# A change to a kernel

A Trainium2 kernel in raw Bass. Each change is traced through the code before it is run; then its result is given, and at the end why.

## The inputs

From the reference program:

~~~python
kernel_name = 'mk_adaln_d2_jaxref_r8_4b4669'
~~~

The reference program's inputs, by name, type and shape:

~~~text
L0_attn_x: float32 [16, 256, 128]
L0_attn_w_q: float32 [128, 1024]
L0_attn_w_kv: float32 [128, 1024]
L0_attn_w_o: float32 [1024, 128]
L0_attn_k_weights: float32 [1, 16, 1, 64]
L0_ffn_norm_weight: float32 [128]
L0_ffn_router_w: float32 [8, 128]
L0_ffn_router_b: float32 [8]
L0_ffn_fc1_w: float32 [8, 512, 128]
L0_ffn_fc1_b: float32 [8, 512]
L0_ffn_fc2_w: float32 [8, 128, 512]
L0_ffn_fc2_b: float32 [8, 128]
L0_c: float32 [16, 128]
L0_wmod: float32 [128, 768]
L1_attn_Wq: float32 [8, 16, 128, 64]
L1_attn_bq: float32 [8, 16, 64]
L1_attn_Wk: float32 [8, 16, 128, 64]
L1_attn_bk: float32 [8, 16, 64]
L1_attn_Wv: float32 [8, 16, 128, 64]
L1_attn_bv: float32 [8, 16, 64]
L1_attn_Wo: float32 [8, 1024, 128]
L1_attn_bo: float32 [8, 128]
L1_attn_ln1_s: float32 [8, 128]
L1_attn_ln1_b: float32 [8, 128]
L1_attn_W1: float32 [8, 128, 512]
L1_attn_b1: float32 [8, 512]
L1_attn_W2: float32 [8, 512, 128]
L1_attn_b2: float32 [8, 128]
L1_attn_ln2_s: float32 [8, 128]
L1_attn_ln2_b: float32 [8, 128]
L1_ffn_Wg: float32 [128, 8]
L1_ffn_We: float32 [8, 128, 128]
L1_ffn_be: float32 [8, 128]
L1_c: float32 [16, 128]
L1_wmod: float32 [128, 768]
~~~

## The kernel

This version passes the check below. Parts that the changes do not touch are left out, as marked.

~~~python
from contextlib import ExitStack
import numpy as np
import concourse.bass as bass
from concourse import mybir
F32 = mybir.dt.float32
F32R = mybir.dt.float32r
BF16 = mybir.dt.bfloat16
I32 = mybir.dt.int32
U32 = mybir.dt.uint32
ALU = mybir.AluOpType
ACT = mybir.ActivationFunctionType
AX = mybir.AxisListType
P = 128
BATCH, SEQ, D = 16, 256, 128
TOKENS = BATCH * SEQ
TILES = TOKENS // P
HEADS, VAL = 16, 64
CH = HEADS * VAL
NC = CH // P
LAYERS = 8
# ... lines 21 to 23 left out
CAP = TOKENS // EXPERTS
MASKED = -1.0e6
MOD_EPS = 1e-5
SA, CA, GA, SB, CB, GB = range(6)
# ... lines 28 to 50 left out
def setup_phase(nc, sem, d, g):
    with ExitStack() as ctx:
        sb = lambda n, s, t=F32: ctx.enter_context(nc.sbuf_tensor(n, s, t))
# ... lines 54 to 77 left out
        def _(pool):
# ... lines 79 to 85 left out
            pool.affine_select(out=g["mask"][:], in_=g["mask"][:], compare_op=ALU.is_ge, fill=MASKED,
                               base=0, pattern=[[-1, P]], channel_multiplier=1).then_inc(made, 1)
            pool.wait_ge(made, 2)
            pool.tensor_copy(g["ident_b"][:], g["ident"][:]).then_inc(made, 1)
            pool.wait_ge(made, 3)
        @block.scalar
        def _(act):
            act.wait_ge(small_in, 48)
            act.activation(cond_e[:], cond[:], ACT.Exp, scale=-1.0).then_inc(exp_done, 1)
            act.wait_ge(exp_done, 1)
        @block.vector
        def _(dve):
# ... lines 98 to 100 left out
            dve.reciprocal(cond_e[:], cond_s[:]).then_inc(silu, 1)
            dve.wait_ge(silu, 2)
            dve.tensor_tensor(cond_s[:], cond[:], cond_e[:], ALU.mult).then_inc(silu, 1)
            dve.tensor_scalar(g["kw"][:], g["kw"][:], 1.0, float(D) ** -0.5, ALU.add, ALU.mult).then_inc(kw_step, 1)
# ... lines 105 to 107 left out
            mod = g["mod"]
            dve.tensor_copy(mod[:], mod_ps[:]).then_inc(mod_step, 1)
            dve.wait_ge(mod_step, 1)
            scales, gates = mod[:, :, CA:CB + 1:3, :], mod[:, :, GA:GB + 1:3, :]
            dve.tensor_scalar(scales, scales, 1.0, None, ALU.add).then_inc(mod_step, 1)
            dve.tensor_scalar(sign[:], gates, 0.0, 2.0, ALU.is_ge, ALU.mult).then_inc(mod_step, 1)
            dve.scalar_tensor_tensor(size[:], gates, -1.0, gates, ALU.mult, ALU.max).then_inc(mod_step, 1)
# ... lines 115 to 117 left out
            dve.scalar_tensor_tensor(gates, size[:], 0.25, sign[:], ALU.max, ALU.mult).then_inc(mod_step, 1)
# ... lines 119 to 121 left out
        def _(pe):
            pe.wait_ge(made, 1)
            pe.wait_ge(silu, 3)
            for k in range(2):
                pe.transpose(ct_ps[:, k, :], cond_s[:, k, :], g["ident"][0:BATCH, 0:BATCH]).then_inc(ct_filled, 1)
            pe.wait_ge(ct_copied, 1)
            pe.wait_ge(wmod_in, 32)
            for k in range(2):
                for j in range(6):
                    last = pe.matmul(mod_ps[:, k, j, :], wmod[:, k, j * D:(j + 1) * D], cond_t[:, k, :],
                                     start=True, stop=True)
            last.then_inc(mod_filled, 1)
def causal_attention_phase(nc, sem, d, g):
    with ExitStack() as ctx:
# ... lines 136 to 141 stand in the diff
        w_o = sb("a_w_o", [P, NC, D])
        stats = sb("a_stats", [P, QT, 6])
        moments = sb("a_moments", [P, QT, 2])
        carrier = sb("a_carrier", [P, 1])
        var_eps = sb("a_var_eps", [P, QT, 1])
# ... lines 147 to 179 stand in the diff
            sp.dma_start(w_raw[:, 0, :], d["w_q"]).then_inc(w_in, 16)
            sp.dma_start(w_raw[:, 1, :], d["w_kv"]).then_inc(w_in, 16)
            sp.dma_start(w_o[:], d["w_o"]).then_inc(w_in, 16)
# ... lines 183 to 189 stand in the diff
                pool.wait_ge(c["rstd_step"], b + 2)
                pool.tensor_tensor(rstd[:], var_eps[:], g["neghalf"][:, 0:QT].unsqueeze(2), ALU.pow).then_inc(c["rstd_ready"], 1)
        @block.scalar
        def _(act):
# ... lines 194 to 480 stand in the diff
        ps = lambda n, s: ctx.enter_context(nc.psum_tensor(n, s, F32))
        GT = 4
        TURNS = TILES // GT
        router_w = sb("r_w", [P, EXPERTS])
        router_b = sb("r_b", [P, EXPERTS])
        stats = sb("r_stats", [P, TILES, 6])
        moments = sb("r_moments", [P, TILES, 2])
        var_eps = sb("r_var_eps", [P, TILES])
        rstd = sb("r_rstd", [P, TILES])
        xn = sb("r_xn", [P, 2, GT, D])
        h_t = sb("r_h_t", [P, 2, GT * P])
        square = sb("r_square", [P, GT, D])
# ... lines 493 to 497 left out
        turned_x = [ps(f"r_turned_x{i}", [P, GT * P]) for i in range(2)]
        turned_h = [ps(f"r_turned_h{i}", [P, GT, D]) for i in range(2)]
        logits_ps = ps("r_logits_ps", [P, GT, EXPERTS])
        w_in, b_in, w_ready, bn_done, stats_ready, var_ready, rstd_ready = (
            sem("r_" + n) for n in "w_in b_in w_ready bn_done stats_ready var_ready rstd_ready".split())
        names = "xn_ready x_turned h_ready logits_filled h_turned squared ms_ready rms_ready hn_ready scaled_ready logits_ready".split()
# ... lines 504 to 507 left out
        def _(sp):
            start_counters(sp, [*c.values(), *hn_stored])
            sp.dma_start(router_w[:], d["router_w"]).then_inc(w_in, 16)
            sp.dma_start(g["norm_w"][:], d["norm_w"]).then_inc(w_in, 16)
            sp.dma_start(router_b[:], d["router_b"].partition_broadcast(P)).then_inc(b_in, 16)
            with sp.Fori(0, TURNS // 2) as m:
                for s in range(2):
                    n = 2 * m + s
                    sp.wait_ge(c["hn_ready"], GT * n + GT + 1)
                    sp.dma_start(g["tokens_dram"][bass.ds(n * GT * P, GT * P), :].rearrange("(t p) d -> p t d", p=P), hn[:, s, :, :])\
# ... lines 518 to 521 left out
        def _(pool):
            tile_rstd(pool, g, moments, var_eps, rstd, stats_ready, var_ready, rstd_ready)
            with pool.Fori(0, TURNS) as n:
# ... lines 525 to 530 left out
        def _(act):
            def modulate(n, s):
                act.wait_ge(c["x_turned"], n + 2)
                for k in range(2):
                    cols = slice(k * SEQ, (k + 1) * SEQ)
                    act.activation(h_t[:, s, cols], turned_x[s][:, cols], ACT.Identity, bias=g["mod"][:, 0, SB, bass.ds(2 * n + k, 1)],
                                   scale=g["mod"][:, 0, CB, bass.ds(2 * n + k, 1)]).then_inc(c["h_ready"], 1)
            def turn(n, s, more):
# ... lines 539 to 544 left out
                for i in range(GT):
                    act.activation(square[:, i, :], turned_h[s][:, i, :], ACT.Square, scale=float(D) ** -0.5,
                                   accum_out=mean_sq[:, i, :]).then_inc(c["squared"], 1)
# ... lines 548 to 550 left out
        def _(dve):
# ... lines 552 to 554 left out
            def normalise(n, s):
                for i in range(GT):
                    dve.tensor_scalar(xn[:, s, i, :], g["x"][:, bass.ds(n * GT + i, 1), :], moments[:, bass.ds(n * GT + i, 1), 0:1],
                                      rstd[:, bass.ds(n * GT + i, 1)], ALU.subtract, ALU.mult).then_inc(c["xn_ready"], 1)
            def turn(n, s, more):
# ... lines 560 to 576 left out
        def _(pe):
            def turn_x(n, s):
                pe.wait_ge(c["xn_ready"], GT * n + GT + 1)
                for i in range(GT):
                    last = pe.transpose(turned_x[s][:, i * P:(i + 1) * P], xn[:, s, i, :], g["ident"][:])
                last.then_inc(c["x_turned"], 1)
            def turn(n, s, more):
# ... lines 584 to 598 left out
def select_phase(nc, sem, d, g):
    with ExitStack() as ctx:
        sb = lambda n, s, t=F32: ctx.enter_context(nc.sbuf_tensor(n, s, t))
        ps = lambda n, s: ctx.enter_context(nc.psum_tensor(n, s, F32))
        ET = [P, EXPERTS, TILES]
        QB = CAP // P
        VALS = 5
# ... lines 606 to 609 left out
        ones = sb("s_ones", [P, P], BF16)
        before = sb("s_before", [P, P], BF16)
# ... lines 612 to 632 left out
        values = sb("s_values", [P, EXPERTS * TILES, QB, VALS], BF16)
# ... lines 634 to 645 left out
        step, prefixed, hot_ready, slotted, split_step = (sem("s_" + n) for n in "step prefixed hot_ready slotted split_step".split())
# ... lines 647 to 802 left out
def experts_phase(nc, sem, d, g):
    with ExitStack() as ctx:
        sb = lambda n, s, t=F32: ctx.enter_context(nc.sbuf_tensor(n, s, t))
        ps = lambda n, s: ctx.enter_context(nc.psum_tensor(n, s, F32))
        QB = CAP // P
        zeros = sb("e_zeros", [P, 8, D])
        bias = sb("e_bias", [LAYERS, 2 * CH])
# ... lines 810 to 825 left out
        turned = [ps(f"e_turned{i}", [P, CAP]) for i in range(2)]
# ... lines 827 to 924 left out
        def _(pe):
# ... lines 926 to 934 left out
            for e in range(EXPERTS + 1):
                if e < EXPERTS:
# ... lines 937 to 941 left out
                    for j in range(NF):
                        if e:
                            pe.wait_ge(c["h_ready"], NF * (e - 1) + j + 1)
                        cols = slice(j * P, (j + 1) * P)
# ... lines 946 to 959 left out
def combine_phase(nc, sem, d, g):
    with ExitStack() as ctx:
        sb = lambda n, s, t=F32: ctx.enter_context(nc.sbuf_tensor(n, s, t))
# ... lines 963 to 966 left out
        ones = sb("c_ones", [P, P])
        gate = [ctx.enter_context(nc.psum_tensor(f"c_gate{i}", [P, 4, D], F32)) for i in range(QX)]
        loaded = [sem(f"c_loaded{q}") for q in range(QX)]
        ones_made, diag_ready, gate_filled, term_ready, x_added = (
            sem("c_" + n) for n in "ones_made diag_ready gate_filled term_ready x_added".split())
# ... lines 972 to 1004 left out
        sb = lambda n, s, t=F32: ctx.enter_context(nc.sbuf_tensor(n, s, t))
        ps = lambda n, s: ctx.enter_context(nc.psum_tensor(n, s, F32))
# ... lines 1007 to 1009 left out
        moments = sb("n_moments", [P, TILES, 2])
        var_eps = sb("n_var_eps", [P, TILES])
        rstd = sb("n_rstd", [P, TILES])
        xn = sb("n_xn", [P, 2, GT, D])
        turned_x = [ps(f"n_turned_x{i}", [P, GT * P]) for i in range(2)]
        xn_ready, x_turned, state_t_ready = (sem("n_" + n) for n in "xn_ready x_turned state_t_ready".split())
        bn_done, stats_ready, var_ready, rstd_ready = (
            sem("n_" + n) for n in "bn_done stats_ready var_ready rstd_ready".split())
# ... lines 1018 to 1052 left out
def stack_phase(nc, sem, d, g):
    UNIT = 4 * P
    UNITS = LAYERS * (TOKENS // UNIT)
# ... lines 1056 to 1058 left out
        sb = lambda n, s, t=F32: ctx.enter_context(nc.sbuf_tensor(n, s, t))
        ps = lambda n, s: ctx.enter_context(nc.psum_tensor(n, s, F32))
# ... lines 1061 to 1065 left out
        w_hi = sb("t_w_hi", [P, 3, CH], F32R)
        w_lo = sb("t_w_lo", [P, 3, CH], F32R)
# ... lines 1068 to 1101 left out
        moments = sb("t_moments", [P, 2, 4, 2])
        var_eps = sb("t_var_eps", [P, 2, 4, 1])
        rstd = sb("t_rstd", [P, 2, 4, 1])
# ... lines 1105 to 1122 left out
        def run(eng, step):
            for t in range(4):
                step(t, t)
            with eng.Fori(0, LAYERS - 1) as layer:
                for i in range(4, 12):
                    step(layer * PER + i, 4 + i, closing=layer + 1 if i == 7 else None, opening=layer + 1 if i == 8 else None)
            for t in range(UNITS - 4, UNITS + 4):
                step(t, t)
# ... lines 1131 to 1180 left out
            def three_pass(out, kind, chunk, s, first):
                cols = slice(chunk * P, (chunk + 1) * P)
                pe.matmul(out, w_hi[:, kind, cols], x_hi[:, s, :], start=first, stop=False, skip_group_check=True)
                pe.matmul(out, w_hi[:, kind, cols], x_lo[:, s, :], start=False, stop=False, skip_group_check=True)
                return pe.matmul(out, w_lo[:, kind, cols], x_hi[:, s, :], start=False, stop=True, skip_group_check=True)
# ... lines 1186 to 1193 left out
            def values(t, s, q, half):
                pe.wait_ge(c["v_drained"], 8 * t + 2 * q + half + 1)
                three_pass(v_ps[:], 2, 2 * q + half, s, True).then_inc(c["v_filled"], 1)
# ... lines 1197 to 1426 left out
            def values(t, s, q, k):
                if k == 0:
                    dve.wait_ge(c["k_ready"], 4 * t + q + 2)
                dve.wait_ge(c["v_filled"], 8 * t + 2 * q + k + 2)
                for n in range(2):
                    last = dve.tensor_tensor_reduce(junk[:, n, :], v_ps[:, n * SEQ:(n + 1) * SEQ],
                                                    feat_k[:, q % 2, k * UNIT + n * SEQ:k * UNIT + (n + 1) * SEQ], 1.0, 0.0,
                                                    ALU.mult, ALU.add, sum_kv[:, s, n, 2 * q + k:2 * q + k + 1])
                last.then_inc(c["v_drained"], 1)
# ... lines 1436 to 1472 left out
            def normalise(u, j, bank, out, rstd_ready, ready):
                dve.wait_ge(rstd_ready, u + 2)
                for i in range(4):
                    dve.tensor_scalar(out[:, i * P:(i + 1) * P], bank[:, i * P:(i + 1) * P], moments[:, j, i, 0:1], rstd[:, j, i, :],
                                      ALU.subtract, ALU.mult).then_inc(ready, 1)
# ... lines 1478 to 1621 left out
        turned = [ctx.enter_context(nc.psum_tensor(f"x_turned{i}", [P, GT, D], F32)) for i in range(2)]
        gated_ready, turned_back, x_added = (sem("x_" + n) for n in "gated_ready turned_back x_added".split())
# ... lines 1624 to 1649 left out
def top2_phase(nc, sem, d, g):
    with ExitStack() as ctx:
        sb = lambda n, s, t=F32: ctx.enter_context(nc.sbuf_tensor(n, s, t))
        ps = lambda n, s: ctx.enter_context(nc.psum_tensor(n, s, F32))
        GT = 4
        TURNS = TILES // GT
        ROW = [P, GT, EXPERTS]
        w_gate = sb("m_w_gate", [P, EXPERTS])
        w_raw = sb("m_w_raw", [P, EXPERTS * D])
        w_hi = sb("m_w_hi", [P, EXPERTS * D], F32R)
        w_lo = sb("m_w_lo", [P, EXPERTS * D], F32R)
        w_bias = sb("m_w_bias", [GT * EXPERTS, GT, D])
        order = sb("m_order", [P, EXPERTS])
        ones = sb("m_ones", [P, P])
# ... lines 1664 to 1666 left out
        moments = sb("m_moments", [P, TILES, 2])
        var_eps = sb("m_var_eps", [P, TILES])
        rstd = sb("m_rstd", [P, TILES])
        xn = sb("m_xn", [P, GT, D])
        h = sb("m_h", [P, GT * P])
        h_hi = sb("m_h_hi", [P, 2, GT * P], F32R)
        h_lo = sb("m_h_lo", [P, 2, GT * P], F32R)
# ... lines 1674 to 1679 left out
        first = sb("m_first", ROW)
# ... lines 1681 to 1687 left out
        bias = sb("m_bias", [P, 2, GT, D])
# ... lines 1689 to 1694 left out
        w_in, b_in, b_zeroed, w_hi_ready, w_split, made, diag_ready, gate_filled, gate_copied, bn_done, stats_ready, var_ready, rstd_ready = (
            sem("m_" + n) for n in "w_in b_in b_zeroed w_hi_ready w_split made diag_ready gate_filled gate_copied bn_done stats_ready "
                                   "var_ready rstd_ready".split())
# ... lines 1698 to 1705 left out
            sp.sem_inc(c["x_added"], 1)
# ... lines 1707 to 1734 left out
                    pool.tensor_tensor(x, x, gated[:], ALU.add).then_inc(c["x_added"], 1)
# ... lines 1736 to 1745 left out
            def modulate(n, s):
                act.wait_ge(c["h_filled"], n + 2)
                for k in range(2):
                    cols = slice(k * SEQ, (k + 1) * SEQ)
                    act.activation(h[:, cols], h_ps[:, cols], ACT.Identity, bias=g["mod"][:, 1, SB, bass.ds(2 * n + k, 1)],
                                   scale=g["mod"][:, 1, CB, bass.ds(2 * n + k, 1)]).then_inc(c["h_ready"], 1)
                act.wait_ge(c["h_ready"], 2 * n + 3)
                act.activation(h_hi[:, s, :], h[:], ACT.Copy).then_inc(c["h_hi_ready"], 1)
# ... lines 1754 to 1770 left out
            def normalise(n):
                for i in range(GT):
                    dve.tensor_scalar(xn[:, i, :], g["x"][:, bass.ds(n * GT + i, 1), :], moments[:, bass.ds(n * GT + i, 1), 0:1],
                                      rstd[:, bass.ds(n * GT + i, 1)], ALU.subtract, ALU.mult).then_inc(c["xn_ready"], 1)
            def split_h(n, s):
                dve.wait_ge(c["h_hi_ready"], n + 2)
                dve.tensor_tensor(h_lo[:, s, :], h[:], h_hi[:, s, :].bitcast(F32), ALU.subtract).then_inc(c["h_split"], 1)
# ... lines 1778 to 1851 left out
            def turn_x(n):
                pe.wait_ge(c["xn_ready"], GT * n + GT + 1)
                for i in range(GT):
                    last = pe.transpose(h_ps[:, i * P:(i + 1) * P], xn[:, i, :], g["ident"][:])
                last.then_inc(c["h_filled"], 1)
            def logits(n):
                pe.wait_ge(c["h_ready"], 2 * n + 3)
                for i in range(GT):
                    last = pe.matmul(logits_ps[:, i, :], h[:, i * P:(i + 1) * P], w_gate[:], start=True, stop=True)
                last.then_inc(c["logits_filled"], 1)
# ... lines 1862 to 1905 left out
        def sem(name):
            used.append(ctx.enter_context(nc.semaphore(name)))
            return used[-1]
# ... lines 1909 to 1914 left out
def program(nc, d, out):
    with ExitStack() as ctx:
        sb = lambda n, s, t=F32: ctx.enter_context(nc.sbuf_tensor(n, s, t))
        g = {
            "x": sb("x", [P, TILES, D]),
            "mod": sb("mod", [P, 2, 6, BATCH]),
            "kw": sb("kw", [P, NC]),
            "ident": sb("ident", [P, P]),
            "ident_b": sb("ident_b", [P, P], BF16),
            "mask": sb("mask", [P, P], BF16),
# ... lines 1925 to 1927 left out
            "picked_in": [ctx.enter_context(nc.semaphore(f"e_picked_in{i}")) for i in range(EXPERTS)],
            "added": [ctx.enter_context(nc.semaphore(f"e_added{i}")) for i in range(EXPERTS)],
# ... lines 1930 to 1994 left out
~~~

## The check

Each version is built for the chip and then run in the instruction-level simulator with its race detector on. The run must end, and the outputs must be finite and agree with the reference within bounds. A version can fail by a data race, a semaphore race, a deadlock, NaN or inf, wrong values, a read of memory that it has not written, or a refusal by the build. The simulator fills memory that was never written with NaN and refuses most reads of bytes that still belong to an earlier tile.

## Change 1, to the kernel above

~~~diff
--- before.py
+++ after.py
@@ -136,6 +136,8 @@
         sb = lambda n, s, t=F32: ctx.enter_context(nc.sbuf_tensor(n, s, t))
         ps = lambda n, s: ctx.enter_context(nc.psum_tensor(n, s, F32))
         QT = SEQ // P
+        PAIRS = HEADS // 2
+        UNITS = BATCH * PAIRS
         w_raw = sb("a_w_raw", [P, 2, CH])
         w_hi = sb("a_w_hi", [P, 2, CH], F32R)
         w_lo = sb("a_w_lo", [P, 2, CH], F32R)
@@ -147,33 +149,44 @@
         rstd = sb("a_rstd", [P, QT, 1])
         xn = sb("a_xn", [P, QT, D])
         h = sb("a_h", [P, SEQ])
-        h_hi = sb("a_h_hi", [P, SEQ], F32R)
-        h_lo = sb("a_h_lo", [P, SEQ], F32R)
+        h_hi = sb("a_h_hi", [P, 2, SEQ], F32R)
+        h_lo = sb("a_h_lo", [P, 2, SEQ], F32R)
         q_t = sb("a_q_t", [P, NC, SEQ])
         kv_t = sb("a_kv_t", [P, NC, SEQ])
-        kv_tok = sb("a_kv_tok", [P, QT, HEADS, VAL + 1])
-        negmax = sb("a_negmax", [P, HEADS // 2, 4])
-        probs = sb("a_probs", [P, 2, 2, 384])
+        kv_tok = sb("a_kv_tok", [P, QT, NC, P])
+        negmax = sb("a_negmax", [P, PAIRS, 4])
+        probs = sb("a_probs", [P, 4, 2, 384])
+        sums = sb("a_sums", [P, 4, 2, 2])
+        inv = sb("a_inv", [P, 4, 2, 2])
         probs_t = sb("a_probs_t", [P, 2, 2, 384])
-        inv = sb("a_inv", [P, 2, 2, 1])
-        y = sb("a_y", [P, QT, HEADS, VAL])
-        y_t = sb("a_y_t", [P, NC, SEQ])
+        y_t = sb("a_y_t", [P, 2, NC, SEQ])
         o_t = sb("a_o_t", [P, SEQ])
         pair = [ps(f"a_pair{i}", [P, 2, 512]) for i in range(2)]
-        bank = [pair[i // 2][:, i % 2, :] for i in range(4)]
-        turn = [ps(f"a_turn{i}", [P, 512]) for i in range(2)]
-        av = ps("a_av", [P, 2, 2, VAL + 1])
-        misc = ps("a_misc", [P, 512])
-        w_in, w_split_hi, w_split_lo, ones = (sem(n) for n in ("a_w_in", "a_w_split_hi", "a_w_split_lo", "a_ones"))
-        names = ("bn_done stats_ready rstd_step rstd_ready xn_ready h_filled h_ready h_hi_ready h_split q_filled q_drained kv_filled "
-                 "kv_drained kvtok_filled kvtok_drained logits_ready negmax_ready probs_ready turned0 turned1 "
-                 "probs_t_ready0 probs_t_ready1 av_ready inv_ready y_ready y_turned0 y_turned1 y_t_ready0 y_t_ready1 o_filled o_ready "
-                 "o_turned x_added").split()
+        turn = ps("a_turn", [P, 2, 512])
+        av = ps("a_av", [P, 2, SEQ])
+        spare = av[:, 1, :].rearrange("p (i t) -> p i t", i=QT)
+        misc = ps("a_misc", [P, 2, SEQ])
+        w_in, w_split_hi, w_split_lo = (sem(n) for n in ("a_w_in", "a_w_split_hi", "a_w_split_lo"))
+        names = ("bn_done stats_ready rstd_step rstd_ready xn_ready h_filled h_ready h_hi_ready h_split qkv_filled q_drained "
+                 "kv_drained kvtok_filled kvtok_drained logits_ready negmax_ready probs_ready inv_ready norm_ready turned "
+                 "probs_t_ready0 probs_t_ready1 av_ready y_t_ready o_filled o_ready o_turned x_added").split()
         c = {n: sem("a_" + n) for n in names}
-        turned, probs_t_ready = (c["turned0"], c["turned1"]), (c["probs_t_ready0"], c["probs_t_ready1"])
-        y_turned, y_t_ready = (c["y_turned0"], c["y_turned1"]), (c["y_t_ready0"], c["y_t_ready1"])
+        probs_t_ready = (c["probs_t_ready0"], c["probs_t_ready1"])
         block = ctx.enter_context(nc.Block())
-        PAIRS = HEADS // 2
+        def run(eng, step):
+            for k in range(-8, 8):
+                step(0, k)
+            with eng.Fori(0, BATCH // 2 - 1) as j:
+                for k in range(8, 24):
+                    step(j, k)
+            for k in range(8, 23):
+                step(BATCH // 2 - 1, k)
+        def live(j, k):
+            return not isinstance(j, int) or 0 <= 2 * PAIRS * j + k < UNITS
+        unit = lambda j, k: 2 * PAIRS * j + k
+        image = lambda j, k: 2 * j + k // PAIRS
+        opens = lambda k: k % PAIRS == 0
+        ends = lambda k: k % PAIRS == PAIRS - 1
         @block.sync
         def _(sp):
             start_counters(sp, c.values())
@@ -183,7 +196,6 @@
             sp.wait_ge(w_in, 48)
         @block.gpsimd
         def _(pool):
-            pool.memset(kv_tok[:, :, :, VAL:VAL + 1], 1.0).then_inc(ones, 1)
             with pool.Fori(0, BATCH) as b:
                 pool.wait_ge(c["stats_ready"], QT * b + QT + 1)
                 pool.tensor_tensor(var_eps[:], moments[:, :, 1:2], g["mod_eps"][:, 0:QT].unsqueeze(2), ALU.add).then_inc(c["rstd_step"], 1)
@@ -194,287 +206,251 @@
             act.wait_ge(w_in, 48)
             for k in range(2):
                 act.activation(w_hi[:, k, :], w_raw[:, k, :], ACT.Copy).then_inc(w_split_hi, 1)
-            def modulate(b):
+            def drain_q(j, k):
+                act.wait_ge(c["qkv_filled"], unit(j, k) + 2)
+                if unit(0, k) >= PAIRS or not isinstance(j, int) or j:
+                    act.wait_ge(c["logits_ready"], unit(j, k) - PAIRS + 2)
+                at = k % PAIRS
+                act.activation(q_t[:, at, :], misc[:, 0, :], ACT.Copy, scale=g["kw"][:, at:at + 1]).then_inc(c["q_drained"], 1)
+            def drain_kvtok(j, k):
+                act.wait_ge(c["kvtok_filled"], unit(j, k) + 2)
+                act.activation(kv_tok[:, :, k % PAIRS, :], spare, ACT.Copy).then_inc(c["kvtok_drained"], 1)
+            def modulate(j, k):
+                b = image(j, k)
                 act.wait_ge(c["h_filled"], b + 2)
-                act.activation(h[:], misc[:, 0:SEQ], ACT.Identity, bias=g["mod"][:, 0, SA, bass.ds(b, 1)],
-                               scale=g["mod"][:, 0, CA, bass.ds(b, 1)]).then_inc(c["h_ready"], 1)
-            def drain_q(b, j):
-                act.wait_ge(c["q_filled"], 4 * b + j + 2)
-                for k in range(2):
-                    last = act.activation(q_t[:, 2 * j + k, :], bank[j][:, k * SEQ:(k + 1) * SEQ], ACT.Copy,
-                                          scale=g["kw"][:, 2 * j + k:2 * j + k + 1])
-                last.then_inc(c["q_drained"], 1)
-            def drain_y(b, j):
-                act.wait_ge(y_turned[1], 2 * b + j + 2)
-                act.activation(y_t[:, 4 * j:4 * j + 4, P:SEQ], turn[1][:].rearrange("p (c t) -> p c t", c=4), ACT.Copy)\
-                   .then_inc(y_t_ready[1], 1)
-            def gate_o(b):
+                act.activation(h[:].rearrange("p (i t) -> p i t", i=QT), spare, ACT.Identity,
+                               bias=g["mod"][:, 0, SA, bass.ds(b, 1)], scale=g["mod"][:, 0, CA, bass.ds(b, 1)]).then_inc(c["h_ready"], 1)
+            def drain_probs(j, k):
+                act.wait_ge(c["turned"], unit(j, k) + 2)
+                act.activation(probs_t[:, k % 2, 1, :], turn[:, 1, 0:384], ACT.Copy).then_inc(probs_t_ready[1], 1)
+            def exponentials(j, k):
+                s, at = k % 4, k % PAIRS
+                act.wait_ge(c["negmax_ready"], unit(j, k) + 2)
+                for head in range(2):
+                    act.activation(probs[:, s, head, 0:P], pair[k % 2][:, head, 0:P], ACT.Exp, bias=negmax[:, at, head:head + 1],
+                                   accum_out=sums[:, s, 0, head:head + 1])
+                    last = act.activation(probs[:, s, head, P:384], pair[k % 2][:, head, P:384], ACT.Exp,
+                                          bias=negmax[:, at, 2 + head:3 + head], accum_out=sums[:, s, 1, head:head + 1])
+                last.then_inc(c["probs_ready"], 1)
+            def gate_o(j, k):
+                b = image(j, k)
                 act.wait_ge(c["o_filled"], b + 2)
-                act.activation(o_t[:], misc[:, 0:SEQ], ACT.Copy, scale=g["mod"][:, 0, GA, bass.ds(b, 1)]).then_inc(c["o_ready"], 1)
-            def heads(b, last_turn):
-                for p in range(PAIRS + 1):
-                    if p < PAIRS:
-                        s = p % 2
-                        act.wait_ge(c["negmax_ready"], PAIRS * b + p + 2)
-                        if p >= 2:
-                            act.wait_ge(turned[1], PAIRS * b + p)
-                        for k in range(2):
-                            act.activation(probs[:, s, k, 0:P], pair[s][:, k, 0:P], ACT.Exp,
-                                           bias=negmax[:, p, k:k + 1])
-                            last = act.activation(probs[:, s, k, P:384], pair[s][:, k, P:384],
-                                                  ACT.Exp, bias=negmax[:, p, 2 + k:3 + k])
-                        last.then_inc(c["probs_ready"], 1)
-                    if p >= 1:
-                        act.wait_ge(turned[1], PAIRS * b + p + 1)
-                        if p >= 3:
-                            act.wait_ge(c["av_ready"], PAIRS * b + p - 1)
-                        act.activation(probs_t[:, (p - 1) % 2, 1, :], turn[1][:, 0:384], ACT.Copy).then_inc(probs_t_ready[1], 1)
-                    if p == 5 and not last_turn:
-                        modulate(b + 1)
-            def turn_of(b, first=False, last=False):
-                if not first:
-                    drain_y(b - 1, 0)
-                drain_q(b, 0)
-                drain_q(b, 1)
-                if not first:
-                    drain_y(b - 1, 1)
-                drain_q(b, 2)
-                drain_q(b, 3)
-                if not first:
-                    gate_o(b - 1)
-                heads(b, last)
-            modulate(0)
-            turn_of(0, first=True)
-            with act.Fori(1, BATCH - 1) as b:
-                turn_of(b)
-            turn_of(BATCH - 1, last=True)
-            drain_y(BATCH - 1, 0)
-            drain_y(BATCH - 1, 1)
-            gate_o(BATCH - 1)
+                act.activation(o_t[:], misc[:, 0, :], ACT.Copy, scale=g["mod"][:, 0, GA, bass.ds(b, 1)]).then_inc(c["o_ready"], 1)
+            def drain_y(j, k):
+                act.wait_ge(c["av_ready"], unit(j, k) + 2)
+                act.activation(y_t[:, k // PAIRS % 2, k % PAIRS, :], av[:, 0, :], ACT.Copy).then_inc(c["y_t_ready"], 1)
+            def step(j, k):
+                if live(j, k + 1):
+                    drain_q(j, k + 1)
+                if live(j, k):
+                    drain_kvtok(j, k)
+                if live(j, k + 6) and opens(k + 6):
+                    modulate(j, k + 6)
+                if live(j, k - 1):
+                    exponentials(j, k - 1)
+                if live(j, k - 5) and ends(k - 5):
+                    gate_o(j, k - 5)
+                if live(j, k - 4):
+                    drain_y(j, k - 4)
+                if live(j, k - 3):
+                    drain_probs(j, k - 3)
+            run(act, step)
         @block.vector
         def _(dve):
             for k in range(2):
                 dve.wait_ge(w_split_hi, k + 1)
                 dve.tensor_tensor(w_lo[:, k, :], w_raw[:, k, :], w_hi[:, k, :].bitcast(F32), ALU.subtract).then_inc(w_split_lo, 1)
-            def stats_of(b):
+            def drain_kv(j, k):
+                dve.wait_ge(c["q_drained"], unit(j, k) + 2)
+                if unit(0, k) >= PAIRS or not isinstance(j, int) or j:
+                    dve.wait_ge(c["logits_ready"], unit(j, k) - PAIRS + 2)
+                dve.tensor_copy(kv_t[:, k % PAIRS, :], misc[:, 1, :]).then_inc(c["kv_drained"], 1)
+            def scale_probs(j, k):
+                s = k % 4
+                dve.wait_ge(c["probs_ready"], unit(j, k) + 2)
+                dve.reciprocal(inv[:, s, :, :], sums[:, s, :, :]).then_inc(c["inv_ready"], 1)
+                dve.wait_ge(c["inv_ready"], unit(j, k) + 2)
+                for head in range(2):
+                    dve.tensor_scalar(probs[:, s, head, 0:P], probs[:, s, head, 0:P], inv[:, s, 0, head:head + 1], None, ALU.mult)
+                    last = dve.tensor_scalar(probs[:, s, head, P:384], probs[:, s, head, P:384], inv[:, s, 1, head:head + 1], None, ALU.mult)
+                last.then_inc(c["norm_ready"], 1)
+            def normalise(j, k):
+                b = image(j, k)
+                dve.wait_ge(c["rstd_ready"], b + 2)
+                for i in range(QT):
+                    dve.tensor_scalar(xn[:, i, :], g["x"][:, bass.ds(b * QT + i, 1), :], moments[:, i, 0:1], rstd[:, i, :],
+                                      ALU.subtract, ALU.mult).then_inc(c["xn_ready"], 1)
+            def split_h(j, k):
+                b, s = image(j, k), k // PAIRS % 2
+                dve.wait_ge(c["h_ready"], b + 2)
+                dve.tensor_copy(h_hi[:, s, :], h[:]).then_inc(c["h_hi_ready"], 1)
+                dve.wait_ge(c["h_hi_ready"], b + 2)
+                dve.tensor_tensor(h_lo[:, s, :], h[:], h_hi[:, s, :].bitcast(F32), ALU.subtract).then_inc(c["h_split"], 1)
+            def find_moments(j, k):
+                b = image(j, k)
                 for i in range(QT):
                     dve.bn_stats(stats[:, i, :], g["x"][:, bass.ds(b * QT + i, 1), :]).then_inc(c["bn_done"], 1)
-            def moments_of(b):
                 dve.wait_ge(c["bn_done"], QT * b + QT + 1)
                 dve.memset(carrier[:], 0.0)
                 for i in range(QT):
                     dve.bn_aggr(moments[:, i, :], stats[:, i, :]).then_inc(c["stats_ready"], 1)
-            def normalise(b):
-                dve.wait_ge(c["rstd_ready"], b + 2)
-                for i in range(QT):
-                    dve.tensor_scalar(xn[:, i, :], g["x"][:, bass.ds(b * QT + i, 1), :], moments[:, i, 0:1], rstd[:, i, :],
-                                      ALU.subtract, ALU.mult).then_inc(c["xn_ready"], 1)
-            def split_h(b):
-                dve.wait_ge(c["h_ready"], b + 2)
-                dve.tensor_copy(h_hi[:], h[:]).then_inc(c["h_hi_ready"], 1)
-                dve.wait_ge(c["h_hi_ready"], b + 2)
-                dve.tensor_tensor(h_lo[:], h[:], h_hi[:].bitcast(F32), ALU.subtract).then_inc(c["h_split"], 1)
-            def drain_y(b, j):
-                dve.wait_ge(y_turned[0], 2 * b + j + 2)
-                dve.tensor_copy(y_t[:, 4 * j:4 * j + 4, 0:P], turn[0][:].rearrange("p (c t) -> p c t", c=4))\
-                   .then_inc(y_t_ready[0], 1)
-            def drain_kv(b, j):
-                dve.wait_ge(c["kv_filled"], 4 * b + j + 2)
-                dve.tensor_copy(kv_t[:, 2 * j:2 * j + 2, :], bank[j].rearrange("p (c t) -> p c t", c=2))\
-                   .then_inc(c["kv_drained"], 1)
-            def drain_kvtok(b, j):
-                i, half = j // 2, j % 2
-                dve.wait_ge(c["kvtok_filled"], 4 * b + j + 2)
-                dve.tensor_copy(kv_tok[:, i, 8 * half:8 * half + 8, 0:VAL],
-                                turn[j % 2][:].rearrange("p (h v) -> p h v", v=VAL)).then_inc(c["kvtok_drained"], 1)
-            def add_x(b):
+            def drain_probs(j, k):
+                dve.wait_ge(c["turned"], unit(j, k) + 2)
+                dve.tensor_copy(probs_t[:, k % 2, 0, :], turn[:, 0, 0:384]).then_inc(probs_t_ready[0], 1)
+            def add_x(j, k):
+                b = image(j, k)
                 x_b = g["x"][:, bass.ds(b * QT, QT), :]
                 dve.wait_ge(c["o_turned"], b + 2)
-                dve.tensor_tensor(x_b, x_b, misc[:, SEQ:2 * SEQ].rearrange("p (i d) -> p i d", i=QT), ALU.add)\
-                   .then_inc(c["x_added"], 1)
-            def heads(b, last_turn):
-                for p in range(PAIRS + 2):
-                    if p < PAIRS:
-                        s = p % 2
-                        dve.wait_ge(c["logits_ready"], PAIRS * b + p + 2)
-                        dve.tensor_reduce(negmax[:, p, 0:2], pair[s][:, :, 0:P],
-                                          AX.X, ALU.max, negate=True)
-                        dve.tensor_reduce(negmax[:, p, 2:4], pair[s][:, :, P:384],
-                                          AX.X, ALU.max, negate=True).then_inc(c["negmax_ready"], 1)
-                    if 1 <= p <= PAIRS:
-                        dve.wait_ge(turned[0], PAIRS * b + p + 1)
-                        if p >= 3:
-                            dve.wait_ge(c["av_ready"], PAIRS * b + p - 1)
-                        dve.tensor_copy(probs_t[:, (p - 1) % 2, 0, :], turn[0][:, 0:384]).then_inc(probs_t_ready[0], 1)
-                    if p >= 2:
-                        dve.wait_ge(c["av_ready"], PAIRS * b + p)
-                        dve.reciprocal(inv[:], av[:, :, :, VAL:VAL + 1]).then_inc(c["inv_ready"], 1)
-                        dve.wait_ge(c["inv_ready"], PAIRS * b + p)
-                        dve.tensor_tensor(y[:, :, 2 * (p - 2):2 * (p - 2) + 2, :], av[:, :, :, 0:VAL],
-                                          inv[:].broadcast_to([P, 2, 2, VAL]), ALU.mult).then_inc(c["y_ready"], 1)
-                    if not last_turn:
-                        if p == 1:
-                            stats_of(b + 1)
-                        if p == 2:
-                            moments_of(b + 1)
-                        if p == 4:
-                            normalise(b + 1)
-                        if p == 7:
-                            split_h(b + 1)
-            def turn_of(b, first=False, last=False):
-                if not first:
-                    drain_y(b - 1, 0)
-                    drain_y(b - 1, 1)
-                drain_kv(b, 0)
-                drain_kv(b, 1)
-                if not first:
-                    add_x(b - 1)
-                drain_kv(b, 2)
-                drain_kv(b, 3)
-                for j in range(4):
-                    drain_kvtok(b, j)
-                heads(b, last)
-            stats_of(0)
-            moments_of(0)
-            normalise(0)
-            split_h(0)
-            turn_of(0, first=True)
-            with dve.Fori(1, BATCH - 1) as b:
-                turn_of(b)
-            turn_of(BATCH - 1, last=True)
-            drain_y(BATCH - 1, 0)
-            drain_y(BATCH - 1, 1)
-            add_x(BATCH - 1)
+                dve.tensor_tensor(x_b, x_b, spare, ALU.add).then_inc(c["x_added"], 1)
+            def find_max(j, k):
+                at = k % PAIRS
+                dve.wait_ge(c["logits_ready"], unit(j, k) + 2)
+                dve.tensor_reduce(negmax[:, at, 0:2], pair[k % 2][:, :, 0:P], AX.X, ALU.max, negate=True)
+                dve.tensor_reduce(negmax[:, at, 2:4], pair[k % 2][:, :, P:384], AX.X, ALU.max, negate=True).then_inc(c["negmax_ready"], 1)
+            def step(j, k):
+                if live(j, k + 6) and opens(k + 6):
+                    normalise(j, k + 6)
+                if live(j, k - 2):
+                    scale_probs(j, k - 2)
+                if live(j, k + 5) and opens(k + 5):
+                    split_h(j, k + 5)
+                if live(j, k + 1):
+                    drain_kv(j, k + 1)
+                if live(j, k - 7) and ends(k - 7):
+                    add_x(j, k - 7)
+                if live(j, k - 3):
+                    drain_probs(j, k - 3)
+                if live(j, k + 8) and opens(k + 8):
+                    find_moments(j, k + 8)
+                if live(j, k):
+                    find_max(j, k)
+            run(dve, step)
             dve.wait_ge(c["x_added"], BATCH + 1)
         @block.tensor
         def _(pe):
-            pe.wait_ge(ones, 1)
             pe.wait_ge(w_split_lo, 2)
-            def three_pass(out, w, chunk):
+            def three_pass(out, w, chunk, s):
                 cols = slice(chunk * P, (chunk + 1) * P)
-                pe.matmul(out, w_hi[:, w, cols], h_hi[:], start=True, stop=False)
-                pe.matmul(out, w_hi[:, w, cols], h_lo[:], start=False, stop=False)
-                return pe.matmul(out, w_lo[:, w, cols], h_hi[:], start=False, stop=True)
-            def turn_x(b):
+                pe.matmul(out, w_hi[:, w, cols], h_hi[:, s, :], start=True, stop=False, skip_group_check=True)
+                pe.matmul(out, w_hi[:, w, cols], h_lo[:, s, :], start=False, stop=False, skip_group_check=True)
+                return pe.matmul(out, w_lo[:, w, cols], h_hi[:, s, :], start=False, stop=True, skip_group_check=True)
+            def fill_qkv(j, k):
+                u, b, chunk, s = unit(j, k), image(j, k), k % PAIRS, k // PAIRS % 2
+                if opens(k):
+                    pe.wait_ge(c["h_split"], b + 2)
+                if chunk == 6 and (not isinstance(b, int) or b >= 1):
+                    pe.wait_ge(c["o_ready"], b + 1)
+                if not isinstance(u, int) or u >= 1:
+                    pe.wait_ge(c["q_drained"], u + 1)
+                three_pass(misc[:, 0, :], 0, chunk, s)
+                if not isinstance(u, int) or u >= 1:
+                    pe.wait_ge(c["kv_drained"], u + 1)
+                three_pass(misc[:, 1, :], 1, chunk, s).then_inc(c["qkv_filled"], 1)
+            def turn_kv(j, k):
+                u, b, chunk = unit(j, k), image(j, k), k % PAIRS
+                pe.wait_ge(c["kv_drained"], u + 2)
+                if not isinstance(u, int) or u >= 1:
+                    pe.wait_ge(c["kvtok_drained"], u + 1)
+                if not isinstance(u, int) or u >= 5:
+                    pe.wait_ge(c["y_t_ready"], u - 3)
+                if chunk == 3 and (not isinstance(b, int) or b < BATCH - 1):
+                    pe.wait_ge(c["h_ready"], b + 3)
+                if chunk == 7 and (not isinstance(b, int) or b >= 1):
+                    pe.wait_ge(c["x_added"], b + 1)
+                for i in range(QT):
+                    last = pe.transpose(spare[:, i, :], kv_t[:, chunk, i * P:(i + 1) * P], g["ident"][:])
+                last.then_inc(c["kvtok_filled"], 1)
+            def turn_probs(j, k):
+                u, s = unit(j, k), k % 4
+                pe.wait_ge(c["norm_ready"], u + 2)
+                for head in range(2):
+                    if not isinstance(u, int) or u >= 1:
+                        pe.wait_ge(probs_t_ready[head], u + 1)
+                    for m in range(3):
+                        last = pe.transpose(turn[:, head, m * P:(m + 1) * P], probs[:, s, head, m * P:(m + 1) * P], g["ident"][:])
+                last.then_inc(c["turned"], 1)
+            def values(j, k):
+                u, b, at = unit(j, k), image(j, k), k % PAIRS
+                for head in range(2):
+                    pe.wait_ge(probs_t_ready[head], u + 2)
+                if not isinstance(u, int) or u >= 1:
+                    pe.wait_ge(c["y_t_ready"], u + 1)
+                pe.wait_ge(c["kvtok_drained"], u + (6 if live(j, k + 4) else 2))
+                if at == 6 and (not isinstance(b, int) or b + 2 < BATCH):
+                    pe.wait_ge(c["h_ready"], b + 4)
+                if at == 2 and (not isinstance(b, int) or b >= 1):
+                    pe.wait_ge(c["x_added"], b + 1)
+                for head in range(2):
+                    rows = slice(head * VAL, (head + 1) * VAL)
+                    pe.matmul(av[rows, 0, :], kv_tok[:, 0, at, rows], probs_t[:, k % 2, head, 0:SEQ],
+                              start=True, stop=False, skip_group_check=True)
+                for head in range(2):
+                    rows = slice(head * VAL, (head + 1) * VAL)
+                    last = pe.matmul(av[rows, 0, P:SEQ], kv_tok[:, 1, at, rows], probs_t[:, k % 2, head, SEQ:384],
+                                     start=False, stop=True, skip_group_check=True)
+                last.then_inc(c["av_ready"], 1)
+            def turn_x(j, k):
+                b = image(j, k)
                 pe.wait_ge(c["xn_ready"], QT * b + QT + 1)
+                if not isinstance(b, int) or b >= 1:
+                    pe.wait_ge(c["kvtok_drained"], unit(j, k) - 6 + 2)
                 for i in range(QT):
-                    last = pe.transpose(misc[:, i * P:(i + 1) * P], xn[:, i, :], g["ident"][:])
+                    last = pe.transpose(spare[:, i, :], xn[:, i, :], g["ident"][:])
                 last.then_inc(c["h_filled"], 1)
-            def fill_q(b, j):
-                for k in range(2):
-                    last = three_pass(bank[j][:, k * SEQ:(k + 1) * SEQ], 0, 2 * j + k)
-                last.then_inc(c["q_filled"], 1)
-            def fill_kv(b, j):
-                pe.wait_ge(c["q_drained"], 4 * b + j + 2)
-                for k in range(2):
-                    last = three_pass(bank[j][:, k * SEQ:(k + 1) * SEQ], 1, 2 * j + k)
-                last.then_inc(c["kv_filled"], 1)
-            def turn_kv(b, j):
-                i, half = j // 2, j % 2
-                pe.wait_ge(c["kv_drained"], 4 * b + (3 if half == 0 else 5))
-                if j >= 2:
-                    pe.wait_ge(c["kvtok_drained"], 4 * b + j)
-                for k in range(4):
-                    last = pe.transpose(turn[j % 2][:, k * P:(k + 1) * P], kv_t[:, 4 * half + k, i * P:(i + 1) * P], g["ident"][:])
-                last.then_inc(c["kvtok_filled"], 1)
-            def turn_y(b, j):
+            def turn_o(j, k):
+                b = image(j, k)
+                pe.wait_ge(c["o_ready"], b + 2)
+                if live(j, k + 7):
+                    pe.wait_ge(c["kvtok_drained"], unit(j, k) + 7 + 2)
                 for i in range(QT):
-                    if j == 1:
-                        pe.wait_ge(y_t_ready[i], 2 * b + 2)
-                    for k in range(4):
-                        last = pe.transpose(turn[i][:, k * P:(k + 1) * P],
-                                            y[:, i, 8 * j + 2 * k:8 * j + 2 * k + 2, :].rearrange("p h v -> p (h v)"), g["ident"][:])
-                    last.then_inc(y_turned[i], 1)
-            def fill_o(b):
-                for j in range(NC):
-                    if j % 4 == 0:
-                        for i in range(QT):
-                            pe.wait_ge(y_t_ready[i], 2 * b + j // 4 + 2)
-                    last = pe.matmul(misc[:, 0:SEQ], w_o[:, j, :], y_t[:, j, :], start=(j == 0), stop=(j == NC - 1))
+                    last = pe.transpose(spare[:, i, :], o_t[:, i * P:(i + 1) * P], g["ident"][:])
+                last.then_inc(c["o_turned"], 1)
+            def fill_o(j, k):
+                u, b, s = unit(j, k), image(j, k), k // PAIRS % 2
+                pe.wait_ge(c["y_t_ready"], u + 2)
+                if live(j, k + 6):
+                    pe.wait_ge(c["q_drained"], u + 6 + 2)
+                    pe.wait_ge(c["kv_drained"], u + 6 + 2)
+                for chunk in range(NC):
+                    last = pe.matmul(misc[:, 0, :], w_o[:, chunk, :], y_t[:, s, chunk, :], start=(chunk == 0), stop=(chunk == NC - 1),
+                                     skip_group_check=True)
                 last.then_inc(c["o_filled"], 1)
-            def turn_o(b):
-                pe.wait_ge(c["o_ready"], b + 2)
-                for i in range(QT):
-                    last = pe.transpose(misc[:, SEQ + i * P:SEQ + (i + 1) * P], o_t[:, i * P:(i + 1) * P], g["ident"][:])
-                last.then_inc(c["o_turned"], 1)
-            def heads(b, first, last_turn):
-                for p in range(PAIRS + 2):
-                    if p < PAIRS:
-                        s = p % 2
-                        if p >= 2:
-                            pe.wait_ge(c["probs_ready"], PAIRS * b + p)
-                        rows = [slice(k * VAL, (k + 1) * VAL) for k in range(2)]
-                        for k in range(2):
-                            pe.matmul(pair[s][:, k, 0:P], q_t[rows[k], p, 0:P], kv_t[rows[k], p, 0:P],
-                                      start=True, stop=False, skip_group_check=True)
-                        for k in range(2):
-                            pe.matmul(pair[s][:, k, P:384], q_t[rows[k], p, P:SEQ], kv_t[rows[k], p, :],
-                                      start=False, stop=False, skip_group_check=True)
-                        for k in range(2):
-                            for at in (0, 2 * P):
-                                last = pe.matmul(pair[s][:, k, at:at + P], g["ident_b"][:], g["mask"][:],
-                                                 start=False, stop=True, skip_group_check=True)
-                        last.then_inc(c["logits_ready"], 1)
-                    if 1 <= p <= PAIRS:
-                        s = (p - 1) % 2
-                        pe.wait_ge(c["probs_ready"], PAIRS * b + p + 1)
-                        for k in range(2):
-                            if p >= 2:
-                                pe.wait_ge(probs_t_ready[k], PAIRS * b + p)
-                            for m in range(3):
-                                last = pe.transpose(turn[k][:, m * P:(m + 1) * P], probs[:, s, k, m * P:(m + 1) * P], g["ident"][:])
-                            last.then_inc(turned[k], 1)
-                    if p >= 2:
-                        s = (p - 2) % 2
-                        if p >= 3:
-                            pe.wait_ge(c["y_ready"], PAIRS * b + p - 1)
-                        for k in range(2):
-                            head = 2 * (p - 2) + k
-                            pe.wait_ge(probs_t_ready[k], PAIRS * b + p)
-                            pe.matmul(av[:, 0, k, :], probs_t[:, s, k, 0:P], kv_tok[:, 0, head, :], start=True, stop=True)
-                            pe.matmul(av[:, 1, k, :], probs_t[:, s, k, P:2 * P], kv_tok[:, 0, head, :], start=True, stop=False)
-                            last = pe.matmul(av[:, 1, k, :], probs_t[:, s, k, 2 * P:3 * P], kv_tok[:, 1, head, :],
-                                             start=False, stop=True)
-                        last.then_inc(c["av_ready"], 1)
-                    if p == 5 and not last_turn:
-                        if not first:
-                            pe.wait_ge(c["x_added"], b + 1)
-                        turn_x(b + 1)
-            def turn_of(b, first=False, last=False):
-                pe.wait_ge(c["h_split"], b + 2)
-                if not first:
-                    pe.wait_ge(c["probs_ready"], PAIRS * b + 1)
-                fill_q(b, 0)
-                if not first:
-                    pe.wait_ge(c["y_ready"], PAIRS * b + 1)
-                    turn_y(b - 1, 0)
-                fill_q(b, 1)
-                fill_q(b, 2)
-                if not first:
-                    turn_y(b - 1, 1)
-                fill_q(b, 3)
-                fill_kv(b, 0)
-                if not first:
-                    fill_o(b - 1)
-                fill_kv(b, 1)
-                if not first:
-                    turn_o(b - 1)
-                fill_kv(b, 2)
-                fill_kv(b, 3)
-                for j in range(4):
-                    turn_kv(b, j)
-                pe.wait_ge(c["kvtok_drained"], 4 * b + 5)
-                heads(b, first, last)
-            turn_x(0)
-            turn_of(0, first=True)
-            with pe.Fori(1, BATCH - 1) as b:
-                turn_of(b)
-            turn_of(BATCH - 1, last=True)
-            pe.wait_ge(c["y_ready"], PAIRS * BATCH + 1)
-            for j in range(2):
-                turn_y(BATCH - 1, j)
-            fill_o(BATCH - 1)
-            turn_o(BATCH - 1)
+            def logits(j, k):
+                u, at, out = unit(j, k), k % PAIRS, pair[k % 2]
+                pe.wait_ge(c["q_drained"], u + 2)
+                pe.wait_ge(c["kv_drained"], u + 2)
+                if not isinstance(u, int) or u >= 2:
+                    pe.wait_ge(c["probs_ready"], u)
+                rows = [slice(head * VAL, (head + 1) * VAL) for head in range(2)]
+                for head in range(2):
+                    pe.matmul(out[:, head, 0:P], q_t[rows[head], at, 0:P], kv_t[rows[head], at, 0:P],
+                              start=True, stop=False, skip_group_check=True)
+                for head in range(2):
+                    pe.matmul(out[:, head, P:384], q_t[rows[head], at, P:SEQ], kv_t[rows[head], at, :],
+                              start=False, stop=False, skip_group_check=True)
+                for head in range(2):
+                    for cols in (0, 2 * P):
+                        last = pe.matmul(out[:, head, cols:cols + P], g["ident_b"][:], g["mask"][:],
+                                         start=False, stop=True, skip_group_check=True)
+                last.then_inc(c["logits_ready"], 1)
+            def step(j, k):
+                if live(j, k + 1):
+                    fill_qkv(j, k + 1)
+                if live(j, k):
+                    turn_kv(j, k)
+                if live(j, k - 3):
+                    turn_probs(j, k - 3)
+                if live(j, k + 6) and opens(k + 6):
+                    turn_x(j, k + 6)
+                if live(j, k - 7) and ends(k - 7):
+                    turn_o(j, k - 7)
+                if live(j, k):
+                    logits(j, k)
+                if live(j, k - 5) and ends(k - 5):
+                    fill_o(j, k - 5)
+                if live(j, k - 4):
+                    values(j, k - 4)
+            run(pe, step)
 def router_phase(nc, sem, d, g):
     with ExitStack() as ctx:
         sb = lambda n, s, t=F32: ctx.enter_context(nc.sbuf_tensor(n, s, t))
~~~

### Trace

1. The hunks, in order.
- Buffers: `PAIRS`, `UNITS`; `h_hi`/`h_lo` get two slots, `probs`/`sums`/`inv` four, `y_t` two; `kv_tok` becomes `[P, QT, NC, P]`.
- PSUM: `pair` 2×2 banks, `turn` 2, `av` `[P, 2, SEQ]` one bank with `spare` as its second half, `misc` `[P, 2, SEQ]` one bank. That is 8 banks.
- Semaphores: `qkv_filled`, `norm_ready`, `turned`, `y_t_ready` are new or merged; `ones` goes.
- Pool: the memset of the ones column goes.
- ACT, DVE, PE: one software pipeline, `run(eng, step)`, over 128 units (16 images × 8 head pairs).

2. Loop bounds. `run` gives k = -8..7 with j=0, then j=0..6 with k=8..23, then j=7 with k=8..22. Unit is 16j+k, so the steps cover -8 to 134. `live` keeps units 0..127. The last `add_x(k-7)` is at k=22: unit 112+15=127. Every image is closed.

3. Starting counters. Counters are waited for at one above the events counted: `qkv_filled` at `unit+2` for unit 0 means one fill above a start of 1. `start_counters(sp, c.values())` covers all of `c`. Its body is left out, but the old waits used the same offset.

4. Does the opening deadlock? DVE step -8 runs `find_moments(0)`, Pool makes rstd, and step -6 runs `normalise(0)`. PE `turn_x` and ACT `modulate` are at step -6, `split_h` at -5, `fill_qkv(0)` at -1. In steady state ACT step k's `exponentials(k-1)` needs the maximum from DVE step k-1. DVE's `scale_probs(k-2)` needs ACT step k-1, and PE's `turn_probs(k-3)` needs DVE step k-1. `fill_o(k-5)` needs `kv_drained` of unit k+1, from DVE step k, which needs only `fill_qkv(k+1)` at the head of PE step k and ACT's `drain_q(k+1)`. No cycle shows.

5. Is the arithmetic of the new attention right? The `probs` columns are q0×k0, then q1×(k0,k1). Transposed, blocks 0 and 1 hold keys 0 for q0 and q1, and block 2 holds keys 1 for q1. `values` multiplies `kv_tok[:, 0]` by `0:SEQ` and adds `kv_tok[:, 1]` times `SEQ:384` into `P:SEQ`. Normalising before the transpose uses `sums` from each Exp, separately for the two query tiles. The values agree with the old form.

6. Accumulate bits. The Trainium skill's PSUM page says a start clears the whole bank's bits in the quadrants written. In `values`, the heads write partitions 0-63 and 64-127, different quadrants, and nothing falls between start and second pass. In `misc`, the q group is complete before the kv group starts. `fill_o`'s eight chunks are consecutive. No open group loses its bits.

7. Slot reuse. `exponentials(k-1)` overwrites the slot of unit k-5, which ACT saw turned in `drain_probs(k-5)` at step k-2. `probs_t` slot (k-3)%2 is rewritten after `turned` of unit k-3, which PE finishes after `values(k-5)`; matmuls complete in program order. `q_t` and `kv_t` wait for `logits_ready` eight units back. `turn_kv` also read the old `kv_t` chunk earlier on the PE queue than that `logits`. These close.

8. The `av` bank has two halves with different users. Can PE write one half while another engine reads the other? `turn_kv` waits `y_t_ready` at `u - 3`, so `drain_y` of unit u-5, the last issued, is over. `values` waits `kvtok_drained` at `u + 6`, so the drain of unit u+4 is over. With at=6 it waits `h_ready`, with at=2 `x_added`. `turn_x` and `turn_o` wait for the current unit's `kvtok_drained`. The chunk==3 and chunk==7 waits of `turn_kv` cover `modulate` and `add_x`. The whole bank is ordered.

9. The `misc` bank likewise: q is half 0 and kv is half 1, both 1 KiB of the same 2 KiB bank, on all quadrants. ACT and DVE are kept apart because `drain_kv` waits `dve.wait_ge(c["q_drained"], unit(j, k) + 2)`. `fill_o` waits both `q_drained` and `kv_drained` of unit u+6. `fill_qkv` chunk 6 waits `o_ready`, covering `gate_o`.

10. Does `fill_qkv(u)` wait for the kv drain of u-1 before touching the bank? It runs `pe.wait_ge(c["q_drained"], u + 1)`, then `three_pass(misc[:, 0, :], 0, chunk, s)`, and only then `pe.wait_ge(c["kv_drained"], u + 1)`. For u=1: PE step -1 issues `fill_qkv(0)`, nothing else is live in that step, and step 0 begins with `fill_qkv(1)`. It waits `q_drained` ≥ 2. DVE's `drain_kv(0)` waits `q_drained` ≥ 2 too. One increment by ACT releases both: PE writes `misc[:, 0, :]` while DVE copies `misc[:, 1, :]`.

11. Could an earlier PE wait order it in steady state? Before `fill_qkv(k+1)` in step k, PE has seen from DVE: `kv_drained` of k-1 (through `turn_kv(k-1)`), `norm_ready` of k-4 (DVE step k-2), and `probs_t_ready[0]` of k-5 (DVE step k-2, after `drain_kv(k-1)`). Through ACT it has `kvtok_drained` of k-1, and ACT's last DVE wait before that is `negmax_ready` of k-3, from DVE step k-3. `drain_kv(k)` belongs to DVE step k-1 after `scale_probs(k-3)`. None of these waits reaches it, so the pair is unordered for steady-state units as well.

12. The bytes are disjoint, so values alone would not suffer in a byte model. The skill's PSUM page says, however, that a TensorE write and a VectorE read on one bank and quadrant collide even at disjoint columns, and the safe rule is to guard by bank.

13. Remaining places. `pair` is written after `probs_ready` of u-2. The `turn` halves are separate banks, each waited for by its own `probs_t_ready`. `y_t` alternates by image. `xn` and `h` are each reread before rewriting through the chains of step 4, and `o_t` because `turn_o` comes before the next image's `fill_o` on PE and `gate_o` waits `o_filled`. SBUF loses `y`, gains small tiles.

14. Forecast: deadlock, values and uninitialised reads close. The fault that stays is the unordered bank sharing in `fill_qkv`, first met at unit 1, where one increment releases both sides. A bank conflict between PE's q write and DVE's kv read is expected; the remaining doubt is whether disjoint columns are reported.

Verdict before the run: it fails with a data race (chance of passing: 27 in 100).

### Result

The version failed with a data race.

~~~text
PsumBankConflict: PSUM bank conflict (core 0): PE WRITE(a_misc) and the earlier DVE READ(a_misc) both use PSUM bank 7, partitions 0-31, and nothing orders them: the earlier instruction is DVE instruction #23 and engine PE is only synchronized with DVE instructions through #22.
Prior Instruction I-776 : DVE TensorCopy wait:S[a_q_drained]>=2 out=[dt.float32@a_kv_t_set:[[2048, 128], [1, 256]]] in=[dt.float32@a_misc_set+256:[[512, 128], [1, 256]]]  update:S[a_kv_drained]++1
Current Instruction I-1430 :  PE Matmult wait:S[a_q_drained]>=2 out=[dt.float32@a_misc_set:[[512, 128], [1, 256]]] in=[dt.float32r@a_h_hi_set:[[512, 128], [1, 256]], dt.float32r@a_w_hi_set+128:[[2048, 128], [1, 128]]] start_tensor_calc=True stop_tensor_calc=False tile_size=(128, 128) tile_position=(0, 0) 
~~~

## Trying a fix

Step 10 found it. I-776 is `drain_kv(0)`, DVE #23, reading `a_misc` at +256; I-1430 is the first q matmul of `fill_qkv(1)`. PE's knowledge ends at DVE #22. The repair must place the kv wait ahead of the q pass.

~~~diff
--- before.py
+++ after.py
@@ -343,7 +343,7 @@
                 if not isinstance(u, int) or u >= 1:
                     pe.wait_ge(c["q_drained"], u + 1)
-                three_pass(misc[:, 0, :], 0, chunk, s)
                 if not isinstance(u, int) or u >= 1:
                     pe.wait_ge(c["kv_drained"], u + 1)
+                three_pass(misc[:, 0, :], 0, chunk, s)
                 three_pass(misc[:, 1, :], 1, chunk, s).then_inc(c["qkv_filled"], 1)
             def turn_kv(j, k):
~~~

Every write of `misc` for unit u now follows the DVE copy of unit u-1. No counter changes, and the same wait already stood before the kv pass, with no signal from PE between the two places, so no new deadlock can arise. The risk is a second fault hidden behind the first, in the shared `av` bank or the slot reuse; the printed waits there recount correctly. Chance of passing: 85 in 100.

The patched version passed the check.

The run confirms that the moved wait closes the conflict and the check reports no second fault behind it; the patched version was not run on a chip. The patch cures the fault, leaving the bank layout and pipeline of the change intact. It gives up the overlap of the three q passes with the previous unit's kv drain. The `q_drained` wait stays, though `kv_drained` now covers it.

## Why change 1 failed

The deciding rule is the one that step 12 takes from the PSUM page: order accesses by bank and quadrant, whatever the columns. Before the change, `fill_kv` reused a q bank only after waiting `q_drained`, so each of those four banks held one kind at a time. On a chip, two accesses that overlap raise `PSUM_COLLISION`, status 1004, and the reader mostly gets wrong data.

The trace in hindsight. Step 10 decided it, naming the very pair and both waits at 2.

Step 11 is too wide: "None of these waits reaches it". Its list leaves out two waits that do reach it for some units. In PE step k-1, `fill_o` waits `kv_drained` at `u + 6 + 2` with u = k-6, covering unit k. `values` with `at == 2` waits `x_added` from `add_x`, which DVE issues after `drain_kv(k)`. So units with chunk 6 are ordered from image 1 on, and units with chunk 0 from image 2 on, since that `x_added` wait needs `b >= 1` in `values`; units with the other six chunks are not.

Step 4: "which needs only" leaves out `drain_kv`'s `logits_ready` wait, eight units back, and the work that stands ahead of it in DVE step k, such as `scale_probs(k-2)`.

Step 13: "gains small tiles" leaves out the larger growth: `y_t` grows by 8 KiB and `probs` by 6 KiB per partition.

Step 3 rests on the unseen body of `start_counters`. The doubt about disjoint columns is settled: they are reported.

To carry over. When a change puts several outputs into one PSUM bank, check that any two accesses to that bank by different engines on a shared quadrant are ordered, by a direct wait or by a chain of waits; disjoint columns give no protection.
